# A change to a kernel

A Trainium2 kernel in raw Bass for eight cores. Each change is traced through the code before it is run; then its result is given, and at the end why.

## The inputs

From the reference program:

~~~python
kernel_name = 'mk_prb_d1_jaxref_2048_3200f4'
def setup_inputs(seed: int = 0):
    np.random.seed(seed)
    _w = jnp.asarray
    def _L0_attn_setup():
        import jax, jax.numpy as jnp
        import numpy as np
        D = 2048
        key = jax.random.key(seed)
        ks = jax.random.split(key, 5)
        scale = 1.0 / np.sqrt(D)
        x = jax.random.normal(ks[0], (4, 4096, D), dtype=jnp.float32)
        Wq = jax.random.normal(ks[1], (D, D), dtype=jnp.float32) * scale
        Wk = jax.random.normal(ks[2], (D, D), dtype=jnp.float32) * scale
        Wv = jax.random.normal(ks[3], (D, D), dtype=jnp.float32) * scale
        Wo = jax.random.normal(ks[4], (D, D), dtype=jnp.float32) * scale
        return {'x': x, 'Wq': Wq, 'Wk': Wk, 'Wv': Wv, 'Wo': Wo}
    _L0_attn_in = _L0_attn_setup()
    def _L0_ffn_setup():
        import jax, jax.numpy as jnp
        import numpy as np
        EPS = 1e-08
        def _quantize(w):
            gamma = jnp.mean(jnp.abs(w))
            return jnp.clip(jnp.round(w / (gamma + EPS)), -1.0, 1.0)
        def _bitlinear(x, w):
            return jnp.matmul(x, _quantize(w).T)
        key = jax.random.key(seed)
        k1, k2, k3, k4 = jax.random.split(key, 4)
        d, h = (2048, 5632)
        x = jax.random.normal(k1, (4, 2048, d), dtype=jnp.float32)
        w1 = jax.random.normal(k2, (h, d), dtype=jnp.float32)
        w2 = jax.random.normal(k3, (h, d), dtype=jnp.float32)
        w3 = jax.random.normal(k4, (d, h), dtype=jnp.float32)
        return {'x': x, 'w1': w1, 'w2': w2, 'w3': w3}
    _L0_ffn_in = _L0_ffn_setup()
    _d = {
        "L0_attn_x": _L0_attn_in["x"],
        "L0_attn_Wq": _L0_attn_in["Wq"],
        "L0_attn_Wk": _L0_attn_in["Wk"],
        "L0_attn_Wv": _L0_attn_in["Wv"],
        "L0_attn_Wo": _L0_attn_in["Wo"],
        "L0_ffn_w1": _L0_ffn_in["w1"],
        "L0_ffn_w2": _L0_ffn_in["w2"],
        "L0_ffn_w3": _L0_ffn_in["w3"],
    }
    _x0 = _d["L0_attn_x"]
    _d["L0_attn_x"] = jax.random.normal(jax.random.fold_in(jax.random.key(seed), 1), (4, 8192, 2048), dtype=_x0.dtype)
    del _x0
    return _d
~~~

## The kernel

This version passes the check below. Parts that the changes do not touch are left out, as marked.

~~~python
import numpy as np
import ml_dtypes
from contextlib import ExitStack
import concourse.bass as bass
import concourse.mybir as mybir
from concourse.bass_utils import run_bass_kernel_spmd
F32 = mybir.dt.float32
BF16 = mybir.dt.bfloat16
F16 = mybir.dt.float16
FP8 = mybir.dt.float8e4
AF = mybir.ActivationFunctionType
ALU = mybir.AluOpType
AX = mybir.AxisListType.X
D = 2048
HH = 5632
NB = 4
SEQ = 8192
T = 4096
G = 4
GT = 1024
NSUB = 8
EC = 16
HC = 44
NP = HC // 2
NT = T // 128
FG = 8
FT = 512
DENOM = float(np.float32(np.sqrt(np.float32(2048.0))) / np.float32(8192.0))
N_EL = float(HH * D)
GRAM = [(i, c) for i in range(EC - 1, -1, -1) for c in range(i // 4 + 1)]
PASSES = len(GRAM) // 8
PROD = [(0, 0, 0), (1, 5, 5), (2, 4, 4), (3, 2, 1), (0, 1, 2), (2, 6, 3), (3, 3, 6)]
STOP = (1, 4, 5, 6)
SIDE = [("cast", w, b) for w in (2, 1, 0) for b in range(EC)]
# ... lines 35 to 44 left out
S_HALF = len(SIDE)
SIDE += [("cast", 3, b) for b in range(EC // 2, EC)] + [("tern", 2, b) for b in range(NP, HC)]
NS = len(SIDE)
POS_Z, POS_A, POS_F, POS_O = 4, 20, 20 + 3 * G * EC, 20 + 3 * G * EC + 3 * NP
POS_END = POS_O + 7
A_FIN = 22
J_FIN = 4
# ... lines 52 to 67 left out
def side_at(pos):
    return range(side_until(pos - 1) if pos else 0, side_until(pos))
def is_act(j):
    return SIDE[j][0] != "tern"
ACT_NO = [sum(is_act(i) for i in range(j)) for j in range(NS + 1)]
CAST_NO = [sum(SIDE[i][0] == "cast" for i in range(j)) for j in range(NS + 1)]
TERN_NO = [sum(SIDE[i][0] == "tern" for i in range(j)) for j in range(NS + 1)]
N12 = 2 * NP
WO_E = [(0, 3), (3, 6), (6, 9), (9, 12), (12, 14), (14, 16)]
O_UNITS = [("w3", k, u) for k in range(4) for u in range(2)] + [("wo", k, 0) for k in range(6)]
O_UNITS += [("w3", k, u) for k in range(4, 7) for u in range(2)]
NO = len(O_UNITS)
UPG = N12 + 2 * NO
WT = 4
O_END = {0: 2, 1: 4, 2: 6, 3: 8, "wo": 14, 4: 16, 5: 18, 6: 20}
J_A, J_F = side_until(POS_A - 1) + 3, side_until(POS_F - 1) - 3
SLOT, SLOT_NO, SLOT_PREV = [], [], []
# ... lines 85 to 91 left out
def build_nc():
    nc = bass.Bass("TRN2", target_bir_lowering=False)
    xin = nc.dram_tensor("xin", [T, D], F32, kind="ExternalInput").ap()
    xprev = nc.dram_tensor("xprev", [T, D], F32, kind="ExternalInput").ap()
    wq_b = nc.dram_tensor("wq_b", [EC, 128, D], F32, kind="ExternalInput").ap()
    wk_b = nc.dram_tensor("wk_b", [EC, 128, D], F32, kind="ExternalInput").ap()
    wk_n = nc.dram_tensor("wk_n", [EC, 128, D], F32, kind="ExternalInput").ap()
    wv_b = nc.dram_tensor("wv_b", [EC, 128, D], F32, kind="ExternalInput").ap()
    wo_b = nc.dram_tensor("wo_b", [EC, 128, D], F32, kind="ExternalInput").ap()
    w1_b = nc.dram_tensor("w1_b", [HC, 128, D], F32, kind="ExternalInput").ap()
    w2_b = nc.dram_tensor("w2_b", [HC, 128, D], F32, kind="ExternalInput").ap()
    w3_b = nc.dram_tensor("w3_b", [HC, 128, D], F32, kind="ExternalInput").ap()
    eye_bi = nc.dram_tensor("eye_bi", [128, 128], BF16, kind="ExternalInput").ap()
    out = nc.dram_tensor("out", [T, D], F32, kind="ExternalOutput").ap()
    s_wqkv = nc.dram_tensor("s_wqkv", [3, EC, 128, D], BF16, kind="Internal").ap()
    s_wo = nc.dram_tensor("s_wo", [2, 128, EC * 1024], BF16, kind="Internal").ap()
    s_w12 = nc.dram_tensor("s_w12", [NP, 2, 128, 7 * 1024], FP8, kind="Internal").ap()
    s_w3 = nc.dram_tensor("s_w3", [2, 7, 2, 128, 11 * 512], FP8, kind="Internal").ap()
    s_xnT = nc.dram_tensor("s_xnT", [G, 128, EC * GT], F16, kind="Internal").ap()
    s_vh = nc.dram_tensor("s_vh", [G, 128, EC * GT], BF16, kind="Internal").ap()
    cast_src = [wq_b, wk_b, wv_b, wo_b]
    tern_src = [w1_b, w2_b, w3_b]
    MAP = 16512
    K = 1024
    def at(name, cols, dt, off):
        return nc.alloc_sbuf_tensor_at(name, [128, cols], dt, offset=MAP + off)
# ... lines 118 to 141 left out
    X = at("X", 7 * 2048, F16, 0)
    wt = [at(f"wt{i}", 7 * 1024, FP8, 28 * K + i * 7 * K) for i in range(WT)]
    wtb = [at(f"wtb{i}", 3 * 1024, BF16, 28 * K + i * 7 * K) for i in range(WT)]
    HS = NP * 256
# ... lines 146 to 156 left out
    S = 205 * K
# ... lines 158 to 171 left out
    def hs(place, j):
        t, p = (hidA, place) if place < 4 else (hidB, place - 4)
        return t[:, p * HS + j * 256:p * HS + (j + 1) * 256]
    def f2t(r, i):
        return (s1[0], s5[0], u2[0], s7[0]) if i == 0 else ob[r > 0]
    with ExitStack() as ctx:
        e = ctx.enter_context
        psA = e(nc.psum_tensor("psA", [128, 2048], F32))
        psB = e(nc.psum_tensor("psB", [128, 2048], F32))
        psX = [psA, psB]
        def bank(b):
            return psX[b // 4][:, (b % 4) * 512:(b % 4 + 1) * 512]
        def sem(name):
            return e(nc.semaphore(name))
        def sems(name, n):
            return [sem(f"{name}{i}") for i in range(n)]
# ... lines 188 to 194 left out
        X_ld, vhat_ld = sem("X_ld"), sem("vhat_ld")
        wt_ld, xr_ld, out_st = sems("wt_ld", WT), sems("xr_ld", 8), sems("out_st", 8)
        consts = sem("consts")
        ln_stat, ln_aggr, ln_rec, ln_nb = sem("ln_stat"), sem("ln_aggr"), sem("ln_rec"), sem("ln_nb")
# ... lines 199 to 205 left out
        hid11, hid_w, h_sum = sem("hid11"), sem("hid_w"), sem("h_sum")
        o_u2, o_u7, o_v22, o_x = sem("o_u2"), sem("o_u7"), sem("o_v22"), sem("o_x")
        out_sum = sem("out_sum")
        ln_std, ln_norm = sem("ln_std"), sem("ln_norm")
# ... lines 210 to 212 left out
        f_s1, f_s5, f_s7, f_sg11, f_sg = sem("f_s1"), sem("f_s5"), sem("f_s7"), sem("f_sg11"), sem("f_sg")
        o_s1, o_s5 = sem("o_s1"), sem("o_s5")
        gram_mm, mir_mm, z_mm, tp_mm = sem("gram_mm"), sem("mir_mm"), sem("z_mm"), sem("tp_mm")
        w_mm, fin_mm, f_mm, o_mm = sem("w_mm"), sem("fin_mm"), sem("f_mm"), sem("o_mm")
        def unit_used(q, n):
            g, k = n // UPG, n % UPG
            if k < N12:
                q.wait_ge(f_mm, 7 * (g * NP + k // 2 + 1))
            else:
                q.wait_ge(o_mm, g * 2 * NO + k - N12 + 1)
        def side_done(q, j):
            if is_act(j):
                q.wait_ge(side_a, ACT_NO[j] + 1)
            else:
                q.wait_ge(side_d, TERN_NO[j] + 1)
        def cast_stored(q, k):
            q.wait_ge(sc_st[k % 2], 16 * (k // 2 + 1))
        def casts_stored(q, k):
            cast_stored(q, k)
            cast_stored(q, k - 1)
        def sync_program(q):
            def x_load(n):
                if n >= 3:
                    q.wait_ge(ln_norm, NT + n - 2)
                q.dma_start(out=xf[n % 3][:], in_=xin[n * 128:(n + 1) * 128, :]).then_inc(xm_ld[n % 3], 16)
            def wv_load(ec):
                cast_stored(q, ec)
                if ec >= 3:
                    q.wait_ge(z_mm, 4 * (ec - 2))
                q.dma_start(out=wvr[ec % 3][:], in_=s_wqkv[2, ec]).then_inc(wv_ld[ec % 3], 16)
            def wkn_load(ec):
                if ec >= 2:
                    q.wait_ge(z_ev, 4 * (ec - 1))
                q.dma_start(out=wkn[ec % 2][:], in_=wk_n[ec]).then_inc(wkn_ld[ec % 2], 16)
            def w_load(a, pi):
                ec, i = a % EC, 3 * a + pi
                if i >= 6:
                    q.wait_ge(w_mm, i - 5)
                elif i >= 3:
                    q.wait_ge(z_mm, 4 * EC)
                if a < EC:
                    if pi == 0:
                        cast_stored(q, 2 * EC + ec)
                    elif pi == 1:
                        cast_stored(q, EC + ec)
                q.dma_start(out=wr[i % 6][:], in_=s_wqkv[pi, ec]).then_inc(wr_ld[i % 6], 16)
            def vh_store(a):
                q.wait_ge(vh, a + 1)
                q.dma_start(out=s_vh[a // EC][:, (a % EC) * GT:(a % EC + 1) * GT],
                            in_=vhr[a % 3][:]).then_inc(vh_st[a % 3], 16)
            def X_load(g):
                src = s_xnT[g // 2].rearrange("p (d t) -> p d t", d=EC)
                for place in range(4):
                    dh, th = place // 2, place % 2
                    t0 = (g % 2) * FT + th * 256
                    q.dma_start(out=X[:, place * 2048:(place + 1) * 2048].rearrange("p (d t) -> p d t", d=8),
                                in_=src[:, 8 * dh:8 * dh + 8, t0:t0 + 256]).then_inc(X_ld, 16)
            def vhat_load(g):
                q.dma_start(out=vhat[:].rearrange("p (e t) -> p e t", e=EC),
                            in_=s_vh[g // 2].rearrange("p (e t) -> p e t", e=EC)[:, :, (g % 2) * FT:(g % 2 + 1) * FT]
                            ).then_inc(vhat_ld, 16)
            def xr_load(r):
                g, p = r // 2, r % 2
                for i in range(2):
                    for b in range(4):
                        row = g * FT + (b // 2) * 256 + i * 128
                        col = p * 1024 + (b % 2) * 512
                        if r:
                            q.wait_ge(out_st[4 * i + b], 16 * r)
                        q.dma_start(out=xr[r > 0][i][b][:], in_=xin[row:row + 128, col:col + 512]
                                    ).then_inc(xr_ld[4 * i + b], 16)
            def unit_load(n):
                g, k = n // UPG, n % UPG
                if n >= WT:
                    unit_used(q, n - WT)
                if k < N12:
                    j, m = k // 2, k % 2
                    if g == 0:
                        q.wait_ge(st_st[k % 2], 16 * (k // 2 + 1))
                    dst, src = wt[n % WT][:], s_w12[j, m]
                else:
                    p = (k - N12) // NO
                    what, i, u = O_UNITS[(k - N12) % NO]
                    if what == "w3":
                        if g == 0 and i == 0:
                            last = p * NP + 11 * u + 10
                            q.wait_ge(st3_st[last % 2], 16 * (last // 2 + 1))
                            q.wait_ge(st3_st[(last - 1) % 2], 16 * ((last - 1) // 2 + 1))
                        dst, src = wt[n % WT][:, 0:11 * 512], s_w3[p, PROD[i][2], u]
                    else:
                        e0, e1 = WO_E[i]
                        if g == 0:
                            casts_stored(q, 3 * EC + p * 8 + (e1 - 1) // 2)
                        dst, src = wtb[n % WT][:, 0:(e1 - e0) * 1024], s_wo[p][:, e0 * 1024:e1 * 1024]
                q.dma_start(out=dst, in_=src).then_inc(wt_ld[n % WT], 16)
            q.dma_start(out=eyeB[:], in_=eye_bi).then_inc(eye_ld, 16)
            for n in range(NT):
                if n >= 8:
                    q.wait_ge(ln_norm, n - 7)
                q.dma_start(out=xp[n % 8][:], in_=xprev[n * 128:(n + 1) * 128, :]).then_inc(xp_ld[n % 8], 16)
            q.wait_ge(gram_mm, 8 * PASSES)
            for n in range(3):
                x_load(n)
            for ec in range(2):
                wv_load(ec)
                wkn_load(ec)
            wv_load(2)
            for v in range(EC):
                if v + 3 < EC:
                    wv_load(v + 3)
                if v + 2 < EC:
                    wkn_load(v + 2)
                if v % 2:
                    x_load((v + 5) // 2)
            for pi in range(3):
                w_load(0, pi)
            for a in range(G * EC):
                v = EC + a
                if a % EC == 0:
                    g = a // EC
                    q.wait_ge(tp_ev, 2 * NSUB * (g + 1))
                    for i in range(4):
                        q.dma_start(out=s_xnT[g][:, i * 4 * GT:(i + 1) * 4 * GT],
                                    in_=xnT[g % 2][:, i * 4 * GT:(i + 1) * 4 * GT]).then_inc(xnT_st[g % 2], 16)
                if a + 1 < G * EC:
                    for pi in range(3):
                        w_load(a + 1, pi)
                if v % 2 and (v + 5) // 2 < NT:
                    x_load((v + 5) // 2)
                if a:
                    vh_store(a - 1)
                if a == 3 * EC + 2:
                    q.wait_ge(ln_norm, 2 * NT)
                    q.wait_ge(tp_mm, 2 * NT)
                    q.wait_ge(xnT_st[0], 2 * 64)
                    X_load(0)
                    q.wait_ge(w_mm, 3 * 3 * EC)
                    for n in range(WT):
                        unit_load(n)
            vh_store(G * EC - 1)
            for g in range(FG):
                for n in range(g * UPG + (0 if g else WT), g * UPG + N12):
                    unit_load(n)
                for p in range(2):
                    n0 = g * UPG + N12 + p * NO
                    for n in range(n0, n0 + 4):
                        unit_load(n)
                    if p == 0:
                        q.wait_ge(hid_w, (g + 1) * NP)
                        if g == 0:
                            for sl in range(3):
                                q.wait_ge(vh_st[sl], 16 * len(range(sl, G * EC, 3)))
                        vhat_load(g)
                    if g == 0 and p == 1:
                        side_done(q, NS - 1)
                        q.wait_ge(side_a, ACT_NO[NS])
                    xr_load(2 * g + p)
                    for n in range(n0 + 4, n0 + 8):
                        unit_load(n)
                    if p == 1 and g + 1 < FG:
                        if g == 0:
                            q.wait_ge(xnT_st[1], 2 * 64)
                        X_load(g + 1)
                    for n in range(n0 + 8, n0 + NO):
                        unit_load(n)
        def tensor_program(q):
            def gram_mms(p, u, n):
                i, c = GRAM[8 * p + u]
                w = 512 if c < i // 4 else (i % 4 + 1) * 128
                return q.matmul(bank(u)[:, 0:w], xn[n][:, i * 128:(i + 1) * 128],
                                xn[n][:, c * 512:c * 512 + w], start=(n == 0), stop=(n == NT - 1))
            def transposes(v):
                n, h = v // 2, v % 2
                q.wait_ge(ln_norm, NT + n + 1)
                if v:
                    q.wait_ge(tp_ev, v)
                for k in range(8):
                    c = 8 * h + k
                    ins = q.matmul(psB[:, 1024 + k * 128:1152 + k * 128], xt[n % 2][:, c * 128:(c + 1) * 128],
                                   eyeB[:], start=True, stop=True)
                ins.then_inc(tp_mm, 1)
            def project(ps, off, w, x):
                for d in range(16):
                    for h in range(2):
                        ins = q.matmul(ps[:, off + h * 512:off + (h + 1) * 512],
                                       w[:, d * 128:(d + 1) * 128],
                                       x[:, d * GT + h * 512:d * GT + (h + 1) * 512],
                                       start=(d == 0), stop=(d == 15))
                return ins
            q.wait_ge(eye_ld, 16)
            q.wait_ge(consts, 3)
            for p in range(PASSES):
                for n in range(NT - 4):
                    if p == 0:
                        q.wait_ge(ln_norm, n + 1)
                    for u in range(8):
                        if p and n == 0:
                            q.wait_ge((gram_evA, gram_evD)[u % 2], 4 * (p - 1) + u // 2 + 1)
                        gram_mms(p, u, n)
                if p == 0:
                    q.wait_ge(ln_norm, NT)
                for u in range(8):
                    for n in range(NT - 4, NT):
                        ins = gram_mms(p, u, n)
                    ins.then_inc(gram_mm, 1)
            q.wait_ge(gram_evA, 4 * PASSES)
            q.wait_ge(gram_evD, 4 * PASSES)
            for j in range(EC - 1):
                if j >= 2:
                    q.wait_ge((mir_evA, mir_evD)[j % 2], j // 2)
                for i in range(j + 1, EC):
                    ins = q.matmul(psX[j % 2][:, (i - j - 1) * 128:(i - j) * 128],
                                   gl[:, gl_off[i] + j * 128:gl_off[i] + (j + 1) * 128],
                                   eyeB[:], start=True, stop=True)
                ins.then_inc(mir_mm, 1)
            q.wait_ge(mir_evA, EC // 2)
            q.wait_ge(mir_evD, EC // 2 - 1)
            for ec in range(EC):
                q.wait_ge(wv_ld[ec % 3], 16 * (ec // 3 + 1))
                for c in range(4):
                    z = 4 * ec + c
                    if z >= 6:
                        q.wait_ge(z_ev, z - 5)
                    for i in range(EC):
                        o = (gl, gl_off[i] + c * 512) if c <= i // 4 else (gu, gu_off[i] + (c - i // 4 - 1) * 512)
                        ins = q.matmul(bank(z % 6), wvr[ec % 3][:, i * 128:(i + 1) * 128],
                                       o[0][:, o[1]:o[1] + 512], start=(i == 0), stop=(i == EC - 1))
                    ins.then_inc(z_mm, 1)
                    if c == 1:
                        transposes(ec)
            q.wait_ge(z_ev, 4 * EC)
            for a in range(G * EC):
                v, g = EC + a, a // EC
                if a % EC == 0:
                    q.wait_ge(tp_ev, 2 * NSUB * (g + 1))
                i = 3 * a
                q.wait_ge(wr_ld[i % 6], 16 * (i // 6 + 1))
                if a:
                    q.wait_ge(q_cp, a)
                project(psA, 0, wr[i % 6], xnT[g % 2]).then_inc(w_mm, 1)
                i = 3 * a + 1
                q.wait_ge(wr_ld[i % 6], 16 * (i // 6 + 1))
                if a:
                    q.wait_ge(k_cp, a)
                project(psA, 1024, wr[i % 6], xnT[g % 2]).then_inc(w_mm, 1)
                if v < 2 * NT:
                    transposes(v)
                if a == A_FIN:
                    q.wait_ge(q_cp, a + 1)
                    q.wait_ge(fin_sum, 1)
                    q.matmul(psA[:, 0:2], onesF[:], pgs[:, 0:2], start=True, stop=True).then_inc(fin_mm, 1)
                i = 3 * a + 2
                q.wait_ge(wr_ld[i % 6], 16 * (i // 6 + 1))
                if a:
                    q.wait_ge(kv_mul, a)
                project(psB, 0, wr[i % 6], xnT[g % 2]).then_inc(w_mm, 1)
                if a == A_FIN:
                    q.wait_ge(fin_t, 2)
            for g in range(FG):
                last = (g + 1) * NP
                q.wait_ge(x_sum, 4 * (g + 1))
                for j in range(NP):
                    n = g * NP + j
                    h = n % 2
                    units = [g * UPG + 2 * j + m for m in range(2)]
                    for m in range(2):
                        q.wait_ge(wt_ld[units[m] % WT], 16 * (units[m] // WT + 1))
                    if j >= 2:
                        q.wait_ge(f_sg11, n - 1)
                        q.wait_ge(hid11, n - 1)
                    elif g:
                        q.wait_ge(out_sum, 8 * (2 * g - 1) + 3 + h)
                    elif j == 0:
                        q.wait_ge(q_cp, G * EC)
# ... lines 487 to 490 left out
                    if n == J_FIN:
                        q.wait_ge(f_c21, n - 1)
                        q.wait_ge(fin_sum, 2)
                        q.matmul(bank(4 * h + 3)[:, 511:512], onesF[:], pgs[:, 2:3], start=True,
                                 stop=True).then_inc(fin_mm, 1)
                    for k, (b, pa, pb) in enumerate(PROD):
# ... lines 497 to 519 left out
                        for m in range(2):
                            for d in range(8):
                                ins = q.matmul(bank(4 * h + b)[:, m * 256:(m + 1) * 256],
                                               wt[units[m] % WT][:, pa * 1024 + d * 128:pa * 1024 + (d + 1) * 128],
                                               X[:, pb * 2048 + d * 256:pb * 2048 + (d + 1) * 256],
# ... lines 525 to 528 left out
                for p in range(2):
                    r = 2 * g + p
                    for o, (what, k, u) in enumerate(O_UNITS):
                        n = g * UPG + N12 + p * NO + o
                        q.wait_ge(wt_ld[n % WT], 16 * (n // WT + 1))
                        if what == "w3":
# ... lines 535 to 557 left out
                            for jj in range(11):
                                j = 11 * u + jj
                                for i in range(2):
                                    ins = q.matmul(bank(4 * i + b), hs(pa, j)[:, i * 128:(i + 1) * 128],
                                                   wt[n % WT][:, jj * 512:(jj + 1) * 512],
                                                   start=(k < 4 and j == 0),
                                                   stop=(j == NP - 1 and k in STOP),
                                                   skip_group_check=True)
                        else:
# ... lines 567 to 569 left out
                            for b in (0, 2, 1, 3):
                                if k == 0:
                                    if b == 0:
                                        q.wait_ge(o_s1, 2 * (r + 1))
                                    elif b == 2:
                                        q.wait_ge(o_s5, 2 * (r + 1))
                                    elif b == 1:
                                        q.wait_ge(o_u2, 2 * (r + 1))
                                    else:
                                        q.wait_ge(o_u7, 2 * (r + 1))
                                th, c = ((0, 0), (1, 1), (0, 1), (1, 0))[b]
                                for ee in range(e0, e1):
                                    for i in range(2):
                                        t0 = ee * FT + th * 256 + i * 128
                                        w0 = (ee - e0) * 1024 + c * 512
                                        ins = q.matmul(bank(4 * i + b), vhat[:, t0:t0 + 128],
                                                       wtb[n % WT][:, w0:w0 + 512],
                                                       start=(b == 1 and ee == 0),
                                                       stop=(b == 1 and ee == EC - 1),
                                                       skip_group_check=True)
                        ins.then_inc(o_mm, 1)
        def vector_program(q):
            def ln_stats(n):
# ... lines 593 to 608 left out
            def ln_scale(n):
                q.wait_ge(ln_std, n + 1)
                if n >= 2:
                    q.wait_ge(ln_norm, n - 1)
                q.reciprocal(rs[n % 2][:], sd[n % 2][:]).then_inc(ln_rec, 1)
                q.wait_ge(ln_rec, n + 1)
                q.tensor_scalar(nb[n % 2][:], mv[n % 2][:, 0:1], rs[n % 2][:], -1.0,
                                ALU.mult, ALU.mult).then_inc(ln_nb, 1)
            def ternary(j):
# ... lines 618 to 650 left out
                if m < 2:
                    q.tensor_tensor(s[4], s[2], s[3], ALU.add, saturate=False).then_inc(t_sum, 1)
                    q.wait_ge(t_sum, 4 * tile + 1)
                    q.tensor_tensor(s[5], s[4], s[0], ALU.subtract, saturate=False).then_inc(t_sum, 1)
# ... lines 655 to 664 left out
            def side(pos):
                for j in side_at(pos):
                    if not is_act(j):
                        ternary(j)
            def thresholds(m0, m1, src):
                q.tensor_scalar(tall[:, m0:m1], src, 0.5 / N_EL, 0.5e-8, ALU.mult,
                                ALU.add).then_inc(fin_t, 1)
                q.wait_ge(fin_t, 1 if m0 == 0 else 3)
                q.tensor_scalar(tneg[:, m0:m1], tall[:, m0:m1], -1.0, None, ALU.mult).then_inc(fin_t, 1)
            def X_sums(g):
                s = [X[:, k * 2048:(k + 1) * 2048] for k in range(7)]
                q.wait_ge(X_ld, 64 * (g + 1))
                q.tensor_tensor(s[4], s[1], s[0], ALU.subtract).then_inc(x_sum, 1)
                q.wait_ge(x_sum, 4 * g + 1)
                q.tensor_tensor(s[5], s[3], s[4], ALU.subtract).then_inc(x_sum, 1)
                q.tensor_tensor(s[1], s[3], s[1], ALU.subtract).then_inc(x_sum, 1)
                q.wait_ge(x_sum, 4 * g + 2)
                q.tensor_tensor(s[6], s[2], s[5], ALU.subtract).then_inc(x_sum, 1)
            def hidden_rest(n):
# ... lines 684 to 689 left out
                q.wait_ge(hid11, n + 1)
                q.tensor_tensor(hs(4, j), hs(2, j), hs(3, j), ALU.add).then_inc(h_sum, 1)
                q.wait_ge(h_sum, 4 * n + 1)
                q.tensor_tensor(hs(5, j), hs(4, j), hs(0, j), ALU.subtract).then_inc(h_sum, 1)
# ... lines 694 to 696 left out
            def two(ap):
                return ap.rearrange("p (m t) -> p m t", m=2)
# ... lines 699 to 706 left out
            for p in range(PASSES):
                for u in range(1, 8, 2):
# ... lines 709 to 711 left out
                    q.tensor_copy(gl[:, gl_off[i] + c * 512:gl_off[i] + c * 512 + w],
                                  bank(u)[:, 0:w]).then_inc(gram_evD, 1)
            for j in range(1, EC - 1, 2):
                w = (3 - j % 4) * 128
# ... lines 716 to 718 left out
                    ins = q.tensor_copy(gl[:, gl_off[j + 1] - w:gl_off[j + 1]], psB[:, 0:w])
                if rest:
                    ins = q.tensor_copy(gu[:, gu_off[j]:gu_off[j + 1]], psB[:, w:w + rest])
                ins.then_inc(mir_evD, 1)
            ln_stats(NT)
            ln_scale(NT)
            for ec in range(EC):
                if ec % 2:
                    ln_stats(NT + (ec + 1) // 2)
                    ln_scale(NT + (ec + 1) // 2)
                q.wait_ge(wkn_ld[ec % 2], 16 * (ec // 2 + 1))
                for c in range(4):
                    z = 4 * ec + c
                    q.wait_ge(z_mm, z + 1)
                    q.scalar_tensor_tensor(wkn[ec % 2][:, c * 512:(c + 1) * 512], bank(z % 6), 1.0,
                                           wkn[ec % 2][:, c * 512:(c + 1) * 512], ALU.mult, ALU.mult,
                                           accum_out=kvs[:, z:z + 1]).then_inc(z_ev, 1)
            q.wait_ge(z_ev, 4 * EC)
            q.tensor_reduce(carry[:], kvs[:].rearrange("p (e c) -> p e c", c=4), AX, ALU.add).then_inc(carry0, 1)
            for a in range(G * EC):
                v, ec = EC + a, a % EC
                if a == A_FIN:
                    q.wait_ge(side_a, ACT_NO[S_ABS12])
                    q.tensor_reduce(pgs[:, 0:2], pg[:, 0:2 * HC].rearrange("p (m h) -> p m h", m=2), AX,
                                    ALU.add).then_inc(fin_sum, 1)
                ln = v % 2 and (v + 1) // 2 < NT
                if ln:
                    ln_stats(NT + (v + 1) // 2)
                for k in range(3):
                    side(POS_A + 3 * a + k)
                if ln:
                    ln_scale(NT + (v + 1) // 2)
                if a == A_FIN:
                    q.wait_ge(fin_mm, 1)
                    thresholds(0, 2, psA[:, 0:2])
                if a == 3 * EC + 6:
                    X_sums(0)
                q.wait_ge(w_mm, 3 * a + 3)
                q.wait_ge(k_cp, a + 1)
                if a:
                    q.wait_ge(kv_scan, a)
                q.tensor_tensor(kvb[:], psB[:, 0:1024], kb[a % 2][:], ALU.mult).then_inc(kv_mul, 1)
                q.wait_ge(kv_mul, a + 1)
                if a:
                    q.wait_ge(vh, a)
                    q.wait_ge(kv_car, a)
                else:
                    q.wait_ge(carry0, 1)
                q.tensor_tensor_scan(kvt[:], sones[:], kvb[:], carry[:, ec:ec + 1],
                                     ALU.mult, ALU.add).then_inc(kv_scan, 1)
                q.wait_ge(kv_scan, a + 1)
                q.tensor_copy(carry[:, ec:ec + 1], kvt[:, GT - 1:GT]).then_inc(kv_car, 1)
                q.wait_ge(q_cp, a + 1)
                if a >= 3:
                    q.wait_ge(vh_st[a % 3], 16 * (a // 3))
                q.tensor_tensor(vhr[a % 3][:], kvt[:], qb[a % 2][:], ALU.mult).then_inc(vh, 1)
            for sl in range(3):
                q.wait_ge(vh_st[sl], 16 * len(range(sl, G * EC, 3)))
            q.wait_ge(xnT_st[1], 2 * 64)
            q.wait_ge(vh, G * EC)
            q.wait_ge(kv_car, G * EC)
            q.wait_ge(side_a, ACT_NO[J_F])
            for g in range(FG):
                for j in range(NP):
                    n = g * NP + j
                    h = n % 2
                    if n == J_FIN:
                        q.wait_ge(side_a, ACT_NO[S_ABS3])
                        q.tensor_reduce(pgs[:, 2:3], pg[:, 2 * HC:3 * HC], AX, ALU.add).then_inc(fin_sum, 1)
                        q.wait_ge(fin_mm, 2)
                        thresholds(2, 3, bank(4 * h + 3)[:, 511:512])
                    cv = cc[:].rearrange("p (m b t) -> p m b t", m=2, b=3)
                    q.wait_ge(f_mm, 7 * n + 2)
                    q.wait_ge(f_s1, n + 1)
                    if n >= 2:
                        q.wait_ge(f_c21, n - 1)
                    q.tensor_tensor(u2[h][:], bank(4 * h + 1), s1[h][:], ALU.add).then_inc(f_u2, 1)
                    if j:
                        hidden_rest(n - 1)
                    q.wait_ge(f_s5, n + 1)
                    q.wait_ge(f_s7, n + 1)
                    q.tensor_tensor(s7[h][:], s7[h][:], s5[h][:], ALU.add).then_inc(f_v22, 1)
                    q.wait_ge(f_v22, n + 1)
                    q.wait_ge(f_u2, n + 1)
                    if n == 0:
                        q.wait_ge(st_st[0], 16 * NP)
                        q.wait_ge(st_st[1], 16 * NP)
                    q.tensor_tensor(cv[:, :, 2, :], two(s7[h][:]), two(u2[h][:]), ALU.add).then_inc(f_c22, 1)
                    q.wait_ge(f_mm, 7 * n + 5)
                    q.wait_ge(f_sg11, n + 1)
                    q.tensor_tensor(hs(0, j), bank(4 * h)[:, 256:512], sg11[h][:], ALU.mult).then_inc(hid11, 1)
                    q.wait_ge(f_mm, 7 * n + 6)
                    q.tensor_tensor(cv[:, :, 1, :], two(bank(4 * h + 2)), two(u2[h][:]), ALU.add).then_inc(f_c12, 1)
                    q.wait_ge(f_mm, 7 * n + 7)
                    q.tensor_tensor(cv[:, :, 0, :], two(bank(4 * h + 3)), two(u2[h][:]), ALU.add).then_inc(f_c21, 1)
                    if g == 0:
                        for k in range(3):
                            side(POS_F + 3 * j + k)
                hidden_rest(g * NP + NP - 1)
                for p in range(2):
                    r = 2 * g + p
                    x = xr[r > 0]
                    if r == 1:
                        q.wait_ge(side_d, TERN_NO[NS])
                        q.wait_ge(side_a, ACT_NO[NS])
                    q.wait_ge(o_mm, NO * r + O_END[1])
                    for i in range(2):
                        t = f2t(r, i)
                        q.wait_ge(o_s1, 2 * r + i + 1)
                        q.tensor_tensor(t[2][:], bank(4 * i + 1), t[0][:], ALU.add).then_inc(o_u2, 1)
                    for i in range(2):
                        t = f2t(r, i)
                        q.wait_ge(o_u2, 2 * r + i + 1)
                        for b in (1, 2):
                            q.wait_ge(xr_ld[4 * i + b], 16 * (r + 1))
                            q.tensor_tensor(x[i][b][:], x[i][b][:], t[2][:], ALU.add).then_inc(o_x, 1)
                    q.wait_ge(o_mm, NO * r + O_END[3])
                    for i in range(2):
                        t = f2t(r, i)
                        q.tensor_tensor(t[3][:], bank(4 * i + 3), t[2][:], ALU.add).then_inc(o_u7, 1)
                    for i in range(2):
                        t = f2t(r, i)
                        q.wait_ge(o_s5, 2 * r + i + 1)
                        q.wait_ge(o_u7, 2 * r + i + 1)
                        q.tensor_tensor(t[3][:], t[3][:], t[1][:], ALU.add).then_inc(o_v22, 1)
                    for i in range(2):
                        t = f2t(r, i)
                        q.wait_ge(o_v22, 2 * r + i + 1)
                        q.wait_ge(xr_ld[4 * i + 3], 16 * (r + 1))
                        q.tensor_tensor(x[i][3][:], x[i][3][:], t[3][:], ALU.add).then_inc(o_x, 1)
                    if r == 0:
                        for k in range(4):
                            side(POS_O + k)
                    q.wait_ge(o_x, 6 * (r + 1))
                    for what, b, bk in (("wo", 3, 1), (4, 0, 0), (5, 1, 2), (6, 2, 3)):
                        q.wait_ge(o_mm, NO * r + O_END[what])
                        for i in range(2):
                            q.wait_ge(xr_ld[4 * i + b], 16 * (r + 1))
                            q.tensor_tensor(x[i][b][:], bank(4 * i + bk), x[i][b][:], ALU.add).then_inc(out_sum, 1)
                        if r == 0 and what != 6:
                            side(POS_O + {"wo": 4, 4: 5, 5: 6}[what])
                        if p == 1 and what == 5 and g + 1 < FG:
                            X_sums(g + 1)
        def scalar_program(q):
            def ln_root(n):
                q.wait_ge(ln_aggr, n + 1)
                if n >= 2:
                    q.wait_ge(ln_rec, n - 1)
                q.activation(sd[n % 2][:], mv[n % 2][:, 1:2], AF.Sqrt, bias=epst[:]).then_inc(ln_std, 1)
            def ln_apply(n):
                i = n - NT
                q.wait_ge(ln_nb, n + 1)
                if n < NT:
                    dst, src = xn[n], xp[n % 8]
                else:
                    dst, src = xt[n % 2], xf[i % 3]
                    if i < 2:
                        q.wait_ge(gram_mm, 8 * PASSES)
                    else:
                        q.wait_ge(tp_mm, 2 * i - 2)
                q.activation(dst[:], src[:], AF.Identity, bias=nb[n % 2][:],
                             scale=rs[n % 2][:]).then_inc(ln_norm, 1)
            def side(pos):
                for j in side_at(pos):
                    what, m, b = SIDE[j]
                    if what == "tern":
                        continue
                    q.wait_ge(sd_ld[SLOT[j]], 16 * SLOT_NO[j])
                    if what == "cast":
                        k = CAST_NO[j]
                        if k >= 2:
                            q.wait_ge(sc_st[k % 2], 16 * (k // 2))
                        q.copy(sco[k % 2][:], sr[SLOT[j]][:]).then_inc(side_a, 1)
                    else:
                        q.activation(sr[SLOT[j]][:], sr[SLOT[j]][:], AF.Abs,
                                     accum_out=pg[:, m * HC + b:m * HC + b + 1]).then_inc(side_a, 1)
            def tp_evict(v):
                n, h = v // 2, v % 2
                g = n // NSUB
                q.wait_ge(tp_mm, v + 1)
                if g >= 2 and n % NSUB == 0 and h == 0:
                    q.wait_ge(xnT_st[g % 2], 64 * (g // 2))
                q.copy(xnT[g % 2][:].rearrange("p (c s) -> p c s", c=EC)[:, 8 * h:8 * h + 8,
                                                                         (n % NSUB) * 128:(n % NSUB + 1) * 128],
                       psB[:, 1024:2048].rearrange("p (c s) -> p c s", c=8)).then_inc(tp_ev, 1)
            def sigmoid_rest(n):
                q.wait_ge(f_c22, n + 1)
                q.wait_ge(f_c12, n + 1)
                q.wait_ge(f_c21, n + 1)
                if n:
                    q.wait_ge(hid_w, n)
                q.activation(sg[:], cc[:, 0:768], AF.Sigmoid).then_inc(f_sg, 1)
            q.wait_ge(consts, 3)
            for n in range(NT):
                ln_root(n)
                if n:
                    ln_apply(n - 1)
            ln_apply(NT - 1)
            for p in range(PASSES):
                if p:
                    side(p - 1)
                for u in range(0, 8, 2):
                    i, c = GRAM[8 * p + u]
                    w = 512 if c < i // 4 else (i % 4 + 1) * 128
                    q.wait_ge(gram_mm, 8 * p + u + 1)
                    q.copy(gl[:, gl_off[i] + c * 512:gl_off[i] + c * 512 + w],
                           bank(u)[:, 0:w]).then_inc(gram_evA, 1)
            for j in range(0, EC - 1, 2):
                w = (3 - j % 4) * 128
                rest = gu_off[j + 1] - gu_off[j]
                q.wait_ge(mir_mm, j + 1)
                ins = q.copy(gl[:, gl_off[j + 1] - w:gl_off[j + 1]], psA[:, 0:w])
                if rest:
                    ins = q.copy(gu[:, gu_off[j]:gu_off[j + 1]], psA[:, w:w + rest])
                ins.then_inc(mir_evA, 1)
            ln_root(NT)
            ln_apply(NT)
            for ec in range(EC):
                if ec % 2:
                    ln_root(NT + (ec + 1) // 2)
                side(POS_Z + ec)
                tp_evict(ec)
                if ec % 2:
                    ln_apply(NT + (ec + 1) // 2)
            for a in range(G * EC):
                v = EC + a
                ln = v % 2 and (v + 1) // 2 < NT
                if ln:
                    ln_root(NT + (v + 1) // 2)
                side(POS_A + 3 * a)
                q.wait_ge(w_mm, 3 * a + 1)
                if a >= 2:
                    q.wait_ge(vh, a - 1)
                q.activation(qb[a % 2][:], psA[:, 0:1024], AF.Copy, scale=DENOM).then_inc(q_cp, 1)
                side(POS_A + 3 * a + 1)
                q.wait_ge(w_mm, 3 * a + 2)
# ... lines 955 to 962 left out
            for g in range(FG):
                for j in range(NP):
# ... lines 965 to 971 left out
                    if g and j < 2:
                        q.wait_ge(o_u2, 4 * g)
                    q.copy(s1[h][:], bank(4 * h)).then_inc(f_s1, 1)
                    if g == 0:
                        side(POS_F + 3 * j)
# ... lines 977 to 979 left out
                    if g and j < 2:
                        q.wait_ge(o_x, 12 * g)
                    q.copy(s5[h][:], bank(4 * h + 2)).then_inc(f_s5, 1)
                    if j:
                        sigmoid_rest(n - 1)
                    q.wait_ge(f_mm, 7 * n + 4)
                    if n >= 2:
                        q.wait_ge(f_c22, n - 1)
                    q.copy(s7[h][:], bank(4 * h + 3)).then_inc(f_s7, 1)
                    if g == 0:
                        side(POS_F + 3 * j + 1)
                    q.wait_ge(f_mm, 7 * n + 5)
                    if n >= 2:
                        q.wait_ge(hid11, n - 1)
                    q.activation(sg11[h][:], bank(4 * h)[:, 0:256], AF.Sigmoid).then_inc(f_sg11, 1)
                    if g == 0:
                        side(POS_F + 3 * j + 2)
                sigmoid_rest(g * NP + NP - 1)
                for p in range(2):
# ... lines 999 to 1002 left out
                    if r == 1:
                        q.wait_ge(side_d, TERN_NO[NS])
                    q.wait_ge(o_mm, NO * r + O_END[0])
                    for i in range(2):
                        if p:
                            q.wait_ge(o_u2, 2 * r - 1 + i)
                        elif i == 0:
                            q.wait_ge(f_u2, (g + 1) * NP)
                        elif r:
                            q.wait_ge(o_u2, 2 * r)
                        q.copy(f2t(r, i)[0][:], bank(4 * i)).then_inc(o_s1, 1)
                    q.wait_ge(o_mm, NO * r + O_END[2])
                    for i in range(2):
                        if p:
                            q.wait_ge(o_v22, 2 * r - 1 + i)
                        elif i == 0:
                            q.wait_ge(f_c22, (g + 1) * NP)
                        elif r:
                            q.wait_ge(o_v22, 2 * r)
                        q.copy(f2t(r, i)[1][:], bank(4 * i + 2)).then_inc(o_s5, 1)
                    for k, b in enumerate((3, 0, 1, 2)):
                        for i in range(2):
# ... lines 1025 to 1032 left out
            def sd_load(j):
                what, m, b = SIDE[j]
                if j < 3:
                    q.wait_ge(ln_norm, NT - 2 + j)
                elif SLOT_PREV[j] < 0:
                    q.wait_ge(z_mm, 4 * EC)
                else:
                    side_done(q, SLOT_PREV[j])
                src = cast_src[m][b] if what == "cast" else tern_src[m][b]
                q.dma_start(out=sr[SLOT[j]][:], in_=src).then_inc(sd_ld[SLOT[j]], 16)
            def loads_behind(j):
                nonlocal loaded
                while loaded < NS and SLOT_PREV[loaded] <= j:
                    sd_load(loaded)
                    loaded += 1
# ... lines 1048 to 1071 left out
            def _(q):
                sync_program(q)
            @block.tensor
            def _(q):
                tensor_program(q)
            @block.vector
            def _(q):
                vector_program(q)
            @block.scalar
            def _(q):
                scalar_program(q)
            @block.gpsimd
            def _(q):
                gpsimd_program(q)
    return nc
_NC_CACHE = [None]
# ... lines 1088 to 1097 left out
    def blk_sq(W):
        return np.ascontiguousarray(
            W.reshape(16, 128, 16, 128).transpose(0, 3, 2, 1).reshape(16, 128, 2048))
    def blk_out(W, R):
        return np.ascontiguousarray(
            W.reshape(2, 1024, R, 2, 128).transpose(0, 2, 4, 3, 1).reshape(2 * R, 128, 2048))
    def blk_h(W, R):
        return np.ascontiguousarray(
            W.reshape(R, 128, 16, 128).transpose(0, 3, 2, 1).reshape(R, 128, 2048))
# ... lines 1107 to 1135 left out
~~~

## The check

Each version is built for the chip and then run in the instruction-level simulator with its race detector on. The run must end, and the outputs must be finite and agree with the reference within bounds. A version can fail by a data race, a semaphore race, a deadlock, NaN or inf, wrong values, a read of memory that it has not written, or a refusal by the build. The simulator fills memory that was never written with NaN and refuses most reads of bytes that still belong to an earlier tile. The race detector takes semaphore waits and drains, with what follows from them, as order. Queue order serves between TensorE's matmuls and transposes, except in the row-tile case below; on another engine it does not order a compute instruction's write after an earlier compute instruction's read, whatever the distance. It also counts as data races, when nothing orders them, two engines on one PSUM bank and 32-partition quadrant, reads included; two matmuls from different row tiles of one tiling mode into one bank and quadrant; and two Pool instructions in which different Q7 cores both read or both write the same 16 partitions, the cores being counted from each operand's start partition. A wait on an engine's compute instruction covers its earlier compute instructions. Most reads of SBUF or PSUM bytes last written under another tensor's name are refused, padding included.

## Change 1, to the kernel above

~~~diff
--- before.py
+++ after.py
@@ -355,7 +355,7 @@
                     unit_load(n)
                 for p in range(2):
                     n0 = g * UPG + N12 + p * NO
-                    for n in range(n0, n0 + 4):
+                    for n in range(n0, n0 + 6):
                         unit_load(n)
                     if p == 0:
                         q.wait_ge(hid_w, (g + 1) * NP)
@@ -363,17 +363,18 @@
                             for sl in range(3):
                                 q.wait_ge(vh_st[sl], 16 * len(range(sl, G * EC, 3)))
                         vhat_load(g)
+                    unit_load(n0 + 6)
                     if g == 0 and p == 1:
                         side_done(q, NS - 1)
                         q.wait_ge(side_a, ACT_NO[NS])
                     xr_load(2 * g + p)
-                    for n in range(n0 + 4, n0 + 8):
+                    for n in range(n0 + 7, n0 + 12):
                         unit_load(n)
                     if p == 1 and g + 1 < FG:
                         if g == 0:
                             q.wait_ge(xnT_st[1], 2 * 64)
                         X_load(g + 1)
-                    for n in range(n0 + 8, n0 + NO):
+                    for n in range(n0 + 12, n0 + NO):
                         unit_load(n)
         def tensor_program(q):
             def gram_mms(p, u, n):
@@ -826,12 +827,6 @@
                         t = f2t(r, i)
                         q.wait_ge(o_s1, 2 * r + i + 1)
                         q.tensor_tensor(t[2][:], bank(4 * i + 1), t[0][:], ALU.add).then_inc(o_u2, 1)
-                    for i in range(2):
-                        t = f2t(r, i)
-                        q.wait_ge(o_u2, 2 * r + i + 1)
-                        for b in (1, 2):
-                            q.wait_ge(xr_ld[4 * i + b], 16 * (r + 1))
-                            q.tensor_tensor(x[i][b][:], x[i][b][:], t[2][:], ALU.add).then_inc(o_x, 1)
                     q.wait_ge(o_mm, NO * r + O_END[3])
                     for i in range(2):
                         t = f2t(r, i)
@@ -841,6 +836,12 @@
                         q.wait_ge(o_s5, 2 * r + i + 1)
                         q.wait_ge(o_u7, 2 * r + i + 1)
                         q.tensor_tensor(t[3][:], t[3][:], t[1][:], ALU.add).then_inc(o_v22, 1)
+                    for i in range(2):
+                        t = f2t(r, i)
+                        q.wait_ge(o_u2, 2 * r + i + 1)
+                        for b in (1, 2):
+                            q.wait_ge(xr_ld[4 * i + b], 16 * (r + 1))
+                            q.tensor_tensor(x[i][b][:], x[i][b][:], t[2][:], ALU.add).then_inc(o_x, 1)
                     for i in range(2):
                         t = f2t(r, i)
                         q.wait_ge(o_v22, 2 * r + i + 1)
~~~

### Trace

1. The hunks in order.
 - Sync, first loop: 6 units instead of 4 go before the `hid_w` wait and `vhat_load(g)`; touches `wt`/`wtb` slots, `wt_ld`, `o_mm`.
 - Sync, second: `unit_load(n0 + 6)` is added before `side_done` and `xr_load`.
 - Sync, third: n0+7..n0+11 precede `X_load(g + 1)`; the tail starts at n0+12.
 - Vector: the block adding `t[2]` into `x[i][1]` and `x[i][2]`, with its `o_u2` and `xr_ld` waits and 4 `o_x` increments, is removed from before the `o_mm` wait for `O_END[3]`.
 - Vector: the same block is put after the `o_v22` loop.

2. Does every unit still load once and in order? NO = 8 + 6 + 6 = 20. The parts are 0..5, 6, 7..11 and 12..19: twenty, ascending. Slot n % 4 and the `wt_ld` counts are unchanged.

3. Can the first sync hunk hang? `unit_load(n0+4)` waits, through `unit_used(q, n - WT)`, for unit n0; n0+5 waits for n0+1, and n0+6 for n0+2. Those are "w3" units with k = 0, 0, 1, whose weights were issued earlier. They read `hs`, not `vhat`. At r = 0 the first `vhat` reader is o = 8, still behind n0+7. Tensor waits in lines 535-557 are left out; nothing printed makes units 0..2 depend on `vhat_load` or this round's `xr_load`.

4. At r = 1, does `side_done(q, NS - 1)` now sit behind a cycle? Unit n0+2 needs round-0 banks drained. Round 0's `out_sum` uses xr loads already issued, and the vector sides at `POS_O` run inside round 0. The printed dependences go backwards only. gpsimd_program is partly left out.

5. A middle round, r = 6: `xr_load` waits `out_st >= 96`, the stores of rounds 0..5. Those follow round-5 sums, not round-6 vector work. The later xr arrival is guarded by every printed `xr_ld` wait.

6. Is `X_load(g + 1)` too late or too early? It now follows the load of n0+11, hence completion of unit n0+7, a later point than n0+3 before. `X_sums(g + 1)` runs after `O_END[5]` = 18; units 12..19 load after `X_load`, which waits for nothing they produce. At g = 7 there is no X_load. Closed. For g = 0, p = 1 the "wo" loads keep `casts_stored`, and the w3 waits at i == 0 still precede all later w3 loads.

7. Vector, counts: `o_x` still gains 4 + 2 = 6 per round, and `q.wait_ge(o_x, 6 * (r + 1))` precedes the output sums. `q.wait_ge(o_x, 12 * g)` on the scalar queue uses whole rounds. The next round's overwrite of `t[2]` comes after that 6-per-round wait, so its readers are covered.

8. What else did the removed block's waits order? At r = 0, `o_u2` reaches 1 and 2 when `t[2]` of i = 0 and i = 1 land. The old block waited `o_u2 >= 1`, then `>= 2`, before the next reader. That reader is `q.tensor_tensor(t[3][:], bank(4 * i + 3), t[2][:], ALU.add).then_inc(o_u7, 1)`, whose loop has no wait of its own. Now only `q.wait_ge(o_mm, NO * r + O_END[3])` separates writer and reader; the moved `o_u2` wait comes after it.

9. Could `o_mm >= 8` imply `o_u2`? It marks units 0..7, all w3 with k = 0..3. The printed tensor waits `q.wait_ge(o_u2, 2 * (r + 1))` stand in the "wo" branch, units 8..13, later. Sync waits on no `o_u2`. The left-out tensor lines could hold one, but k = 3 writes banks 3 and 7, which `t[2]`'s writer never touches.

10. Does VectorE queue order suffice? One Vector instruction separates each write from its read. The Trainium skill's VectorE page says the drain does not make a same-engine read-after-write safe; it also reports that one intervening op removed the stale reads measured, which is silicon timing. The check takes semaphore waits and drains as order, and none remains. The kernel itself waits `x_sum` across one intervening op. At r = 15 the pattern is the same: `o_u2` would be 31 and 32, unwaited before `t[3]`.

11. Values would likely stay right, and no hang was found. The fault met first is the unordered vector read of `t[2]` in round 0, present on every schedule. The remaining doubt is the left-out tensor lines and distance on the vector queue. The forecast is a data race.

Verdict before the run: it fails with a data race (chance of passing: 14 in 100).

### Result

The version failed with a data race.

~~~text
RaceCondition: Single-core race (core 0)
READ(u20_141) without proper synchronization with prior op WRITE(u20_141) which is DVE instruction #1539, but this READ is only synchronized with DVE instructions through #1538.
Prior Instruction I-45020 : DVE TensorTensor out=[dt.float32@u20_141_set:[[512, 128], [1, 512]]] in=[dt.float32@psA_set+512:[[2048, 128], [1, 512]], dt.float32@s10_137_set:[[512, 128], [1, 512]]] op=AluOpType.add  update:S[o_u2]++1
Current Instruction I-45024 : DVE TensorTensor out=[dt.float32@s70_143_set:[[512, 128], [1, 512]]] in=[dt.float32@psA_set+1536:[[2048, 128], [1, 512]], dt.float32@u20_141_set:[[512, 128], [1, 512]]] op=AluOpType.add  update:S[o_u7]++1
~~~

## Trying a fix

Step 8 found this: `u20_141` is `t[2]` for i = 0, written by #1539 (`o_u2`) and read by the `o_u7` add into `s70_143`, synchronized only through #1538. The reading loop needs its own `o_u2` wait, which leaves the moved block where the change put it.

~~~diff
--- before.py
+++ after.py
@@ -831,4 +831,5 @@
                     for i in range(2):
                         t = f2t(r, i)
+                        q.wait_ge(o_u2, 2 * r + i + 1)
                         q.tensor_tensor(t[3][:], bank(4 * i + 3), t[2][:], ALU.add).then_inc(o_u7, 1)
                     for i in range(2):
~~~

Each round adds two to `o_u2`, so 2 * r + i + 1 counts exactly the write of `t[2]` that this read uses, and the earlier vector work on `t[3]` with it. Both increments come from the loop before, so the wait cannot hang. The six `o_x` increments per round stay. What remains is a second fault hidden by the first, likely only in the left-out lines or the reordered sync loads, whose printed dependences go backwards. Chance of passing: 86 in 100.

The patched version passed the check.

The run confirms that the pair is ordered for both i and that no further fault shows with all hunks in place; the patched version was not run on a chip. It cures the fault and gives up no part of the change: the `xr_ld` waits and the `o_x` additions stay late. The `o_u2` wait kept in the moved block is now redundant but harmless. The sync hunks passed only together with the vector move, so none is proven alone.

## Why change 1 failed

The deciding rule is the check's: on the Vector queue a read after a write needs a semaphore wait or drain that covers the write. Before the change, the `o_u2` waits of the block between the two loops gave that order as a side effect of guarding that block's own reads of `t[2]`.

The VectorE page of the Trainium skill agrees: the drain does not make a same-engine read-after-write safe. It also reports that one intervening Vector op removed the stale reads measured. Here the i = 1 addition, its `o_s1` wait and an `o_mm` wait lie between the reported pair, so harm on a chip is unclear (not run).

The trace in hindsight. One detail of step 8 is false: for i = 0 the `o_mm` wait is not the only one between writer and reader, because the `o_s1` wait of i = 1 lies there too. It orders Scalar's copy and not the `t[2]` write, so the conclusion stands. Steps 8 to 10 decided the case. Recounted, 20 units per part, 6 `o_x` per round, `O_END[3]` = 8, and 31 and 32 at r = 15 all hold. Steps 3, 4 and 9 leaned partly on left-out lines and said so. The pass of the patched version, which keeps the new sync order, settles the hang doubts of steps 3 and 4 for the simulator only.

To carry over. When a block is moved later on an engine's queue, check each wait inside it for reads and writes left behind that relied on it. Each of these that no other wait or drain still covers needs one before it that covers the producer.
